# Four message-passing layers of a graph network over nodes and edges

A Trainium2 kernel in raw Bass, and a series of changes to it. Each change is traced through the code, then its result is given.

The kernel runs four graph layers, each with an edge phase (`edges0` to `edges3`) and node phases, over 100000 edges and 6250 nodes. In the last two edge phases the edges are taken four rows at a time: the sync engine loads attributes, the vector engine builds one-hot matrices in the 16 slots of `oh`, and the tensor engine multiplies them with messages into PSUM banks, which the vector engine adds into per-block accumulators. The scalar engine copies transposes out of PSUM and applies the activations. Every engine walks the same quads as a software pipeline, and counting semaphores such as `agg_done`, `pre_done` and `msg_done` order it against the others. `barrier` separates phases by having five engines drain and count `phase_end`.

## The inputs

The reference program's inputs, by name, type and shape:

~~~text
x: float32 [6250, 128]
src: int32 [100000]
dst: int32 [100000]
edge_attr_4: float32 [100000, 4]
edge_attr_64: float32 [100000, 64]
edge_attr_8: float32 [100000, 8]
edge_weight: float32 [100000]
node_vec1: float32 [6250, 1]
L0_gnn_W: float32 [128, 128]
L0_gnn_gamma: float32 [128]
L0_gnn_beta: float32 [128]
L1_gnn_W_msg: float32 [128, 128]
L1_gnn_b_msg: float32 [128]
L1_gnn_W_upd: float32 [128, 128]
L1_gnn_b_upd: float32 [128]
L2_gnn_w1: float32 [320, 128]
L2_gnn_b1: float32 [128]
L2_gnn_w2: float32 [128, 128]
L2_gnn_b2: float32 [128]
L2_gnn_wg: float32 [320, 128]
L2_gnn_bg: float32 [128]
L2_gnn_wu: float32 [256, 128]
L2_gnn_bu: float32 [128]
L3_gnn_w_lin1_s: float32 [32, 32]
L3_gnn_w_lin1_v: float32 [32, 32]
L3_gnn_fc_w1: float32 [8, 64]
L3_gnn_fc_w2: float32 [64, 128]
L3_gnn_w_lin2_s: float32 [64, 32]
L3_gnn_w_lin2_v: float32 [64, 32]
~~~

## The kernel

This version passes the check below. Parts that the changes do not touch are left out, as marked.

~~~python
from contextlib import ExitStack
import concourse.bass as bass
from concourse import mybir
ALU = mybir.AluOpType
ACT = mybir.ActivationFunctionType
F32 = mybir.dt.float32
I32 = mybir.dt.int32
BF16 = mybir.dt.bfloat16
AX = mybir.AxisListType
P = 128
N = 6250
E = 100000
D = 128
NB = (N + P - 1) // P
NBT = NB + 1
ROWS = (E + P - 1) // P
EPAD = ROWS * P
RING = 16
GROUP = RING // 2
CHUNKS = (ROWS + NB - 1 + P - 1) // P
ITEMS = (ROWS + NB - 1 + RING - 1) // RING * RING
META = CHUNKS * P
LEAD = 32
NOWHERE = NBT * P + 512
EP, EC = 125, E // 125
COPIES = 4
EPS = 1e-5
MUL = 32
SILU_NORM = 1.6791767923989418
L3W = 320
BIGW = NBT * 512
QUADS = ITEMS // 4
assert ITEMS <= META and EP * EC == E and NBT % 2 == 0 and QUADS % 8 == 0
def gnn_layers(nc, x, src, dst, edge_attr_4, edge_attr_64, edge_attr_8, edge_weight,
               W0, gamma, beta, Wmsg, bmsg, Wupd, bupd, w1, b1, w2, b2, wg, bg, wu, bu,
               wl1s, wl1v, fc1, fc2, wl2s, wl2v, out):
    with ExitStack() as ctx:
        ctx.enter_context(nc.allow_non_contiguous_dma(reason="single columns and interleaved weights, once each"))
        def sb(name, shape, dt=F32):
            return ctx.enter_context(nc.sbuf_tensor(name, shape, dt))
        def sem(name):
            return ctx.enter_context(nc.semaphore(name))
        def dram(name, shape, dt=F32):
            return nc.dram_tensor(name, shape, dt, kind="Internal").ap()
# ... lines 45 to 50 left out
        X = sb("X", [P, NBT, D])
# ... lines 52 to 62 left out
        G = sb("G", [P, RING, 256])
# ... lines 64 to 67 left out
        tri, iota_p, icol = sb("tri", [P, P]), sb("iota_p", [P, 1]), sb("icol", [P, CHUNKS])
        bn_raw = sb("bn_raw", [P, NBT, 6])
        ln = sb("ln", [P, 5, NBT])
        MEAN, HALF, VAR, RSTD, NMR = range(5)
        deg, rdeg = sb("deg", [P, NBT]), sb("rdeg", [P, NBT])
        W0T, WmT, WuT = sb("W0T", [P, P]), sb("WmT", [P, P]), sb("WuT", [P, P])
        WPQ, We2, w2s, wus = sb("WPQ", [P, 512]), sb("We2", [P, 256]), sb("w2s", [P, P]), sb("wus", [P, 2, P])
        Wl1, Wl2 = sb("Wl1", [P, P]), sb("Wl2", [P, 3, P])
        bias3 = sb("bias3", [3, 4 * P + 512], BF16)
        b2_quad = sb("b2_quad", [3, 4 * P], BF16)
        BR_MSG, BR_UPD, BR_B2, BR_BU, BR_Q = 0, P, 2 * P, 3 * P, 4 * P
        dup, spare = sb("dup", [P, RING]), sb("spare", [P, RING])
        WORK = 7040
        work = sb("work", [P, WORK])
        def view(at, shape):
            n = 1
            for d in shape:
                n *= d
            assert at + n <= WORK
            v = work[:, at:at + n]
            if len(shape) == 2:
                return v.rearrange("p (a b) -> p a b", b=shape[1])
            if len(shape) == 3:
                return v.rearrange("p (a b c) -> p a b c", b=shape[1], c=shape[2])
            return v
        pre_s, sg = view(0, [4, 256]), view(1024, [8, 256])
        sil, silT = view(3072, [4, 128]), view(3584, [4, 128])
        msg, ohT = view(4096, [4, L3W]), view(5376, [4, 128])
        aT, a12 = view(5888, [4, 128]), view(6400, [RING, 12])
        w_it, to_spare = view(5888, [META]), view(1024 + 2048, [META])
        gam, bet, bn = view(6784, [D]), view(6912, [D]), view(0, [4, D])
        pre2, sg2 = view(0, [4, 256]), view(1024, [2, 4, 128])
        sil2, silT2, msg2 = view(3072, [4, 128]), view(3584, [4, 128]), view(4096, [2, 4, 128])
        ohT2 = view(5120, [256]).bitcast(BF16).rearrange("p (a b) -> p a b", b=128)
        eT2 = view(5376, [2, 128])
        a64 = view(5632, [8, 64])
        rq = view(6144, [2, 256])
        spare3 = big[:, NBT * L3W:BIGW]
        fc1q = spare3[0:32, 0:256].rearrange("p (a b) -> p a b", b=P)
        fc2q = spare3[:, 256:512]
        pr3 = spare3[:, 512:2560].rearrange("p (s j c t f) -> p s j c t f", s=2, j=4, c=2, t=4)
# ... lines 109 to 117 left out
        setup_at = [16000]
        def setup(shape, dt=F32):
            n = 1
            for d in shape[1:]:
                n *= d
            v = big[0:shape[0], setup_at[0]:setup_at[0] + n]
            setup_at[0] += n
            v = v if dt is F32 else v.bitcast(dt)
            return v if len(shape) == 2 else v.rearrange("p (a b) -> p a b", b=shape[2])
        wraw, dup_junk = setup([P, 3, P]), view(3968, [P])
        cnt = setup([P, NB + 3])
        S = setup([P, NB + 3])
        Si = setup([P, 2, NB + 3], I32)
        pl = setup([P, 6, NB + 1])
        it_b, it_a = setup([P, CHUNKS]), setup([P, CHUNKS])
        it_ai, it_off = setup([P, CHUNKS], I32), setup([P, CHUNKS])
        flag = setup([1, 1], I32)
        s_f, s_i = sb("s_f", [P, 8]), sb("s_i", [P, 4], I32)
        s_bb = setup([P, P])
# ... lines 137 to 139 left out
        bank = [ctx.enter_context(nc.psum_tensor(f"bank{i}", [P, 512], F32)) for i in range(8)]
# ... lines 141 to 156 left out
        bias_split, bias_in, q_hi, q_step = sem("bias_split"), sem("bias_in"), sem("q_hi"), sem("q_step")
        stored = [sem(f"stored{k}") for k in range(2)]
        out_done = sem("out_done")
        def Phase(name, names):
            return {n: sem(f"{name}_{n}") for n in names.split()}
        scattered = [sem(f"scattered{k}") for k in range(COPIES)]
        zeroed, sums_in = sem("zeroed"), sem("sums_in")
        EDGE = [Phase("l0", "idx_ready oh_ready t_done ev_done row_done w_done same_ready dup_done spare_done sum_done out_ready"),
                Phase("l1", "oh_ready agg_done acc_done"),
                Phase("l2", "oh_ready t_done ev_done pre_done add_done sil_done gate_done "
                            "t2_done ev2_done m_done msg_done agg_done acc_done"),
                Phase("l3", "oh_ready t_done ev_done h_done hid_done w_done "
                            "prod_done vec_done es_done agg_done acc_done")]
        pre = Phase("pre", "stat ln_ready rstd_ready h_ready t_done tT_ready mm_done evac")
        POST = [Phase("post0", "s z a"),
                Phase("post1", "s h_ready a_ready t_done tT_ready mm_done final"),
                Phase("post2", "s a h_ready a_ready t_done tT_ready mm_done sig_done final"),
                Phase("post3", "a_ready t_done tT_ready mm_done final")]
        barrier_no = {}
        def barrier(eng):
            n = barrier_no[eng] = barrier_no.get(eng, 0) + 1
            eng.drain().then_inc(phase_end, 1)
            eng.wait_ge(phase_end, 5 * n)
        def held(eng, s, value):
            eng.wait_ge(s, value)
            eng.sem_inc(gate, 1)
        def edge_steps(eng, depth, top, body):
            top(0)
            for k in range(RING):
                body(k, k, 0, lambda lag: k >= lag)
            with eng.Fori(RING, ITEMS, RING) as turn:
                top(turn)
                for k in range(RING):
                    body(turn + k, k, turn, lambda lag: True)
            top(ITEMS)
            for k in range(depth):
                body(ITEMS + k, k, ITEMS, lambda lag: k < lag)
        def dma_value(per_item, before, turn, k, lag):
            uses = (turn if per_item == 16 else turn * (per_item // 16))
            return uses + before + per_item * ((k - lag) // RING + 1)
        G_USES = 16 * (ITEMS // RING)
        A_BEFORE = {0: 0, 3: 16 * (ITEMS // RING)}
# ... lines 199 to 212 left out
        def landed(each, ring, q, k, lag):
            if isinstance(q, int):
                return each * ((q - lag) // ring + 1)
            return (q - k) * (each // ring) + each * ((k - lag) // ring + 1)
        def block_steps(eng, depth, body):
            for b in range(4):
                body(b, b % 2, lambda lag: b >= lag)
            with eng.Fori(2, NBT // 2) as pair:
                body(pair * 2, 0, lambda lag: True)
                body(pair * 2 + 1, 1, lambda lag: True)
            for b in range(NBT, NBT + depth):
                body(b, b % 2, lambda lag: b - NBT < lag)
        def at(a, b):
            return a[:, bass.ds(b, 1), :].rearrange("p o f -> p (o f)")
# ... lines 227 to 248 left out
        N_LOADS = 2 + len(loads)
        block = ctx.enter_context(nc.Block())
        @block.sync
        def _(sp):
# ... lines 253 to 259 left out
                sp.dma_start(to, of).then_inc(weights_in, 16)
            sp.wait_ge(blocks_ready, 1)
            sp.dma_start(blk_i[:, :].rearrange("(p c) o -> p (c o)", p=EP), blk_ids).then_inc(blocks_out, 16)
            sp.dma_start(blk_f[:, :].rearrange("(p c) o -> p (c o)", p=EP), blk_floats[:, 0:EC]).then_inc(blocks_out, 16)
            sp.wait_ge(blocks_ready, 2)
            sp.dma_start(bin_next, s_f[0:64, 5:6]).then_inc(blocks_out, 16)
            sp.wait_ge(bias_split, 1)
            for q in range(3):
                sp.dma_start(bias3[q:q + 1, :], br_p[0:1, q, :]).then_inc(bias_in, 16)
                for j in range(4):
                    sp.dma_start(b2_quad[q:q + 1, j * P:(j + 1) * P], br_p[0:1, q, BR_B2:BR_B2 + P]).then_inc(bias_in, 16)
            sp.wait_ge(bias_in, 15 * 16)
            barrier(sp)
            def store_table(layer, before):
                u, wid = NBT * layer, table[layer].shape[1]
                def body(b, s, live):
                    sp.wait_ge(pre["evac"], b + (1 + u))
                    sp.dma_start(table[layer][bass.ds(b * P, P), :], out_s[:, s, 0:wid]).then_inc(stored[s], 16)
                block_steps(sp, 0, body)
                for s in range(2):
                    sp.wait_ge(stored[s], before + 16 * (NBT // 2))
                barrier(sp)
# ... lines 282 to 285 left out
                def top(turn):
                    sp.load(regs, row_row[0:1, bass.ds(turn + LEAD, RING)])
                def load(k, turn):
                    r = sp.snap(regs[k], min_val=0, max_val=ROWS - 1)
                    sp.dma_start(src_b[:, k, :], e_src[bass.ds(r * P, P), :].rearrange("e o -> (o e)").partition_broadcast(P)
                                 ).then_inc(attr_in[k], 16)
# ... lines 292 to 302 left out
                def top(item):
                    sp.load(regs, row_row[0:1, bass.ds(item + LEAD, RING)])
                def body(q, k, live):
                    if live(2):
                        held(sp, ph["t_done"], q - 1)
                    for j in range(4):
                        r = sp.snap(regs[k % 4 * 4 + j], min_val=0, max_val=ROWS - 1)
                        sp.dma_start(a64[:, k % 2 * 4 + j, :], e_a64[bass.ds(r * P, P), :]).then_inc(attr2[k % 2], 16)
# ... lines 311 to 314 left out
                def top(item):
                    sp.load(regs, row_row[0:1, bass.ds(item + LEAD, RING)])
                def body(q, k, live):
                    if live(8):
                        held(sp, ph["vec_done"], q - 7)
                        held(sp, ph["es_done"], q - 7)
                    for j in range(4):
                        r = sp.snap(regs[k % 4 * 4 + j], min_val=0, max_val=ROWS - 1)
                        sp.dma_start(a8q[:, k, j, :], e_a8[bass.ds(r * P, P), :]).then_inc(attr3[k], 16)
                        sp.dma_start(a4q[:, k, j, :], e_a4[bass.ds(r * P, P), :]).then_inc(attr3[k], 16)
                quad_steps(sp, 0, top, body, 8)
            def load_fc():
                sp.wait_ge(fc_zero, 1)
                for j in range(4):
                    sp.dma_start(fc1q[8 * j:8 * j + 8, j // 2, 64 * (j % 2):64 * (j % 2) + 64], fc1).then_inc(fc_in, 16)
                for h in range(2):
                    sp.dma_start(fc2q[64 * h:64 * h + 64, 128 * h:128 * h + 128], fc2).then_inc(fc_in, 16)
            for layer in range(4):
                if layer == 3:
# ... lines 334 to 394 left out
            def tails():
                for to, of in ((e_src, s_i[0:TN, 0:1]), (e_dst, s_i[0:TN, 1:2]), (e_w, s_f[0:TN, 0:1]),
                               (e_a4, s_64[0:TN, 0:4]), (e_a8, s_64[0:TN, 0:8]), (e_a64, s_64[0:TN, 0:64])):
                    pool.dma_start(to[T0:EPAD, :], of).then_inc(small_copied, 16)
# ... lines 399 to 468 left out
            def scatter(turn, k, i, uses):
                if k % GROUP == 0:
                    held(pool, ph["idx_ready"], uses[0])
                held(pool, ph["out_ready"], i + 1)
                held(pool, scattered[k % COPIES], uses[1])
                pool.indirect_dma_start(sums[k % COPIES], bass.IndirectOffsetOnAxis(ap=idx[:, k:k + 1], axis=0),
                                        z_out[:, k, :], None, compute_op=ALU.add).then_inc(scattered[k % COPIES], 16)
# ... lines 476 to 500 left out
        def _(pe):
# ... lines 502 to 552 left out
                def body(q, k, live):
                    if live(1):
                        o = (k - 1) % 2
                        pe.wait_ge(quad_in[0][(k - 1) % 4], landed(64, 4, q, k, 1))
                        if live(1 + 2):
                            pe.wait_ge(ph["acc_done"], 4 * q - 8)
                        pe.wait_ge(ph["oh_ready"], q)
                        for j in range(4):
                            n = (k - 1) % 4 * 4 + j
                            mm = t.matmul(bank[4 * o + j][:, 0:wid], oh[:, n, :], G[:, n, 0:wid], start=True, stop=True)
                        mm.then_inc(ph["agg_done"], 1)
                quad_steps(pe, 1, lambda item: None, body, 4)
                barrier(pe)
            def edges0():
                ph = EDGE[0]
                regs = [pe.alloc_register(f"zblk{k}") for k in range(RING)]
                def top(turn):
                    pe.load(regs, blk_row[0:1, bass.ds(turn + (LEAD - 4), RING)])
                def body(n, k, turn, live):
                    if live(1):
                        s = (k - 1) % RING
                        if live(1 + 2):
                            pe.wait_ge(ph["ev_done"], n - 1 - 1)
                        pe.wait_ge(ph["oh_ready"], n - 1 + 1)
                        t.transpose(bank[s % 2][:, 0:P], oh[:, s, :], ident[:]).then_inc(ph["t_done"], 1)
                    if live(4):
                        s = (k - 4) % RING
                        if live(4 + 2):
                            pe.wait_ge(ph["w_done"], n - 4 - 1)
                        pe.wait_ge(ph["ev_done"], n - 4 + 1)
                        b = pe.snap(regs[k], min_val=0, max_val=NB)
                        t.matmul(bank[2 + s % 2][:, 0:P], ohT[:, s % 4, :], at(Tz, b), start=True, stop=True).then_inc(ph["row_done"], 1)
                    if live(5):
                        s = (k - 5) % RING
# ... lines 587 to 589 left out
                        pe.wait_ge(ph["w_done"], n - 5 + 1)
                        t.matmul(bank[4 + s % 2][:, 0:P], same[:, s % 4, :], scaled[:, s % 4, :], start=True, stop=True).then_inc(ph["sum_done"], 1)
                edge_steps(pe, 5, top, body)
                barrier(pe)
            def edges2():
                ph = EDGE[2]
                regs = [pe.alloc_register(f"qblk{k}") for k in range(RING)]
                def top(item):
                    pe.load(regs, blk_row[0:1, bass.ds(item + (LEAD - 4), RING)])
                def body(q, k, live):
                    if live(1):
                        pe.wait_ge(ph["ev_done"], q)
                        if live(2):
                            pe.wait_ge(ph["add_done"], q - 1)
                        for j in range(4):
                            b = pe.snap(regs[k % 4 * 4 + j], min_val=0, max_val=NB)
# ... lines 606 to 609 left out
                            if j % 2 == 1:
                                for i in (j - 1, j):
                                    h = 64 * (i % 2)
                                    mm = t.matmul(bank[1 + i % 2][:, i // 2 * 256:i // 2 * 256 + 256], eT2[h:h + 64, i // 2, :],
                                                  We2[h:h + 64, :], start=False, stop=True)
                        mm.then_inc(ph["pre_done"], 1)
                    if live(2):
                        if live(3):
                            pe.wait_ge(ph["ev2_done"], q - 2)
                        pe.wait_ge(ph["sil_done"], q - 1)
                        for j in range(4):
                            mm = t.transpose(bank[3][:, j * P:(j + 1) * P], sil2[:, j, :], ident[:])
                        mm.then_inc(ph["t2_done"], 1)
                    if live(0):
                        pe.wait_ge(ph["oh_ready"], q + 1)
                        pe.wait_ge(attr2[k % 2], landed(64, 2, q, k, 0))
                        if live(1):
                            pe.wait_ge(ph["ev_done"], q)
                        for j in range(4):
                            t.transpose(bank[0][:, j * P:(j + 1) * P], oh[:, k % 4 * 4 + j, :], ident[:])
                        for j in range(2):
                            mm = t.transpose(bank[4][:, j * P:(j + 1) * P],
                                             a64[:, k % 2 * 4 + 2 * j:k % 2 * 4 + 2 * j + 2, :].rearrange("p a f -> p (a f)"), ident[:])
                        mm.then_inc(ph["t_done"], 1)
                    if live(2):
                        if live(3):
                            pe.wait_ge(ph["msg_done"], q - 2)
                        pe.wait_ge(ph["ev2_done"], q - 1)
                        t.matmul(bank[5][:, :], ones_b[0:3, :], b2_quad[:, :], start=True, stop=False)
                        for j in range(4):
                            mm = t.matmul(bank[5][:, j * P:(j + 1) * P], silT2[:, j, :], w2s[:], start=False, stop=(j == 3))
                        mm.then_inc(ph["m_done"], 1)
                    if live(3):
                        if live(3 + 2):
                            pe.wait_ge(ph["acc_done"], 4 * q - 16)
                        pe.wait_ge(ph["msg_done"], q - 2)
                        for j in range(4):
                            mm = t.matmul(bank[6 + (k - 3) % 2][:, j * P:(j + 1) * P], oh[:, (k - 3) % 4 * 4 + j, :],
                                          msg2[:, (k - 3) % 2, j, :], start=True, stop=True)
                        mm.then_inc(ph["agg_done"], 1)
                quad_steps(pe, 3, top, body, 4)
                barrier(pe)
            def edges3():
                ph = EDGE[3]
                pe.wait_ge(fc_ready, 1)
                def body(q, k, live):
                    if live(1):
                        if live(2):
                            pe.wait_ge(ph["hid_done"], q - 1)
                        pe.wait_ge(ph["ev_done"], q)
                        for h in range(2):
                            mm = t.matmul(bank[1][:, h * P:(h + 1) * P], fc1q[:, h, :], aT3[0:32, (k - 1) % 2, :], start=True, stop=True)
                        mm.then_inc(ph["h_done"], 1)
                    if live(2):
                        if live(4):
                            pe.wait_ge(ph["prod_done"], q - 3)
                        pe.wait_ge(ph["hid_done"], q - 1)
                        for h in range(2):
                            mm = t.matmul(bank[2 + k % 2][:, h * 256:(h + 1) * 256], hid3[:, k % 2, h * P:(h + 1) * P], fc2q[:, :],
                                          start=True, stop=True)
                        mm.then_inc(ph["w_done"], 1)
                    if live(0):
                        if live(1):
                            pe.wait_ge(ph["ev_done"], q)
                        pe.wait_ge(attr3[k % 8], landed(128, 8, q, k, 0))
                        t.transpose(bank[0][0:32, 0:P], a8q[:, k % 8, :, :].rearrange("p a f -> p (a f)"), ident[:]).then_inc(ph["t_done"], 1)
                    if live(4):
                        pe.wait_ge(ph["oh_ready"], q - 3)
                        pe.wait_ge(ph["vec_done"], q - 3)
                        pe.wait_ge(ph["es_done"], q - 3)
                        for j in range(4):
                            if live(5):
                                pe.wait_ge(ph["acc_done"], 4 * q - 19 + j)
                            mm = t.matmul(bank[4 + j][:, 0:L3W], oh[:, k % 4 * 4 + j, :], msg3[:, k % 4, j, :], start=True, stop=True)
                        mm.then_inc(ph["agg_done"], 1)
                quad_steps(pe, 4, lambda item: None, body, 8)
                barrier(pe)
            def node_updates(layer):
# ... lines 688 to 692 left out
                def body(b, s, live):
                    if live(0):
# ... lines 695 to 699 left out
                        for q, (of, c, w, _) in enumerate(parts):
                            mm = t.transpose(bank[s][0:w, q * P:(q + 1) * P], of[:, s, c:c + w], ident[:])
                        mm.then_inc(ph["t_done"], 1)
                    if live(1):
                        o = 1 - s
# ... lines 705 to 715 left out
            def batch_sums():
                for which, of in enumerate((acc[0], big[:, NBT * 128:2 * NBT * 128].rearrange("p (b f) -> p b f", f=128))):
                    pe.wait_ge(POST[0]["s"], 2 + which)
                    for b in range(NB):
                        rows = P if b < NB - 1 else N - (NB - 1) * P
                        mm = t.matmul(bank[which][:, 0:P], ones[0:rows, :], of[0:rows, b, :], start=(b == 0), stop=(b == NB - 1))
                    mm.then_inc(POST[0]["z"], 1)
                barrier(pe)
# ... lines 724 to 731 left out
        def _(act):
            a = nc.scalar
            barrier(act)
            def normed(ph, b, s, reused, release, before=0):
                if reused:
                    act.wait_ge(release, b + (before - 1))
                a.activation(hs[:, s, :], at(X, b), ACT.Relu, scale=ln[:, RSTD, bass.ds(b, 1)],
                             bias=ln[:, NMR, bass.ds(b, 1)]).then_inc(ph["h_ready"], 1)
# ... lines 740 to 762 left out
            def edges1():
                barrier(act)
            def edges0():
                ph = EDGE[0]
                def body(n, k, turn, live):
                    if live(2):
                        s = (k - 2) % RING
                        act.wait_ge(ph["t_done"], n - 2 + 1)
                        if live(2 + 4):
                            act.wait_ge(ph["row_done"], n - 2 - 3)
                        a.activation(ohT[:, s % 4, :], bank[s % 2][:, 0:P], ACT.Copy).then_inc(ph["ev_done"], 1)
                    if live(4):
                        s = (k - 4) % RING
# ... lines 776 to 778 left out
                        a.activation(scaled[:, s % 4, :], bank[2 + s % 2][:, 0:P], ACT.Copy,
                                     scale=w_it[:, bass.ds(n - 4, 1)]).then_inc(ph["w_done"], 1)
                edge_steps(act, 4, lambda turn: None, body)
                barrier(act)
            def edges2():
                ph = EDGE[2]
                def body(q, k, live):
                    if live(2):
                        act.wait_ge(ph["t2_done"], q - 1)
                        if live(3):
                            act.wait_ge(ph["m_done"], q - 2)
                        a.activation(silT2.rearrange("p a b -> p (a b)"), bank[3][:, :], ACT.Copy).then_inc(ph["ev2_done"], 1)
                    if live(1):
                        act.wait_ge(ph["add_done"], q)
                        if live(2):
                            act.wait_ge(ph["t2_done"], q - 1)
                        a.activation(sil2, pre2[:, :, 0:P], ACT.Silu).then_inc(ph["sil_done"], 1)
                        if live(3):
                            act.wait_ge(ph["msg_done"], q - 2)
                        a.activation(sg2[:, (k - 1) % 2, :, :], pre2[:, :, P:2 * P], ACT.Tanh, scale=0.5).then_inc(ph["gate_done"], 1)
                    if live(0):
                        act.wait_ge(ph["t_done"], q + 1)
                        if live(1):
                            act.wait_ge(ph["pre_done"], q)
                        a.activation(ohT2.rearrange("p a b -> p (a b)"), bank[0][:, :], ACT.Copy)
                        a.activation(eT2.rearrange("p a b -> p (a b)"), bank[4][:, 0:256], ACT.Copy).then_inc(ph["ev_done"], 1)
                quad_steps(act, 2, lambda item: None, body, 4)
                barrier(act)
            def edges3():
                ph = EDGE[3]
                def body(q, k, live):
                    if live(0):
                        act.wait_ge(ph["t_done"], q + 1)
                        if live(2):
                            act.wait_ge(ph["h_done"], q - 1)
                        a.activation(aT3[0:32, k % 2, :], bank[0][0:32, 0:P], ACT.Copy).then_inc(ph["ev_done"], 1)
                    if live(1):
                        act.wait_ge(ph["h_done"], q)
                        if live(3):
                            act.wait_ge(ph["w_done"], q - 2)
                        a.activation(hid3[:, (k - 1) % 2, :], bank[1][:, 0:256], ACT.Silu, scale=float(8 ** -0.5)).then_inc(ph["hid_done"], 1)
                    if live(3):
                        act.wait_ge(ph["prod_done"], q - 2)
                        if live(7):
                            act.wait_ge(ph["agg_done"], q - 6)
                        o = k - 3
                        for j in range(4):
                            pr, to = pr3[:, o % 2, j, :, :, :], msg3[:, o % 4, j, :]
                            a.activation(to[:, 0:P], pr[:, 0, :, :].rearrange("p t f -> p (t f)"), ACT.Copy, scale=a4q[:, o % 8, j, 0:1])
                            last = a.activation(to[:, P:P + 64], pr[:, 1, 0:2, :].rearrange("p t f -> p (t f)"), ACT.Copy,
                                                scale=a4q[:, o % 8, j, 1:2])
                        last.then_inc(ph["es_done"], 1)
                quad_steps(act, 3, lambda item: None, body, 8)
                barrier(act)
            def node_updates(layer):
# ... lines 834 to 836 left out
                def body(b, s, live):
                    if live(0):
                        if layer < 3:
                            normed(ph, b, s, live(2), ph["final"] if layer == 1 else ph["t_done"])
                        if live(2):
                            act.wait_ge(ph["t_done"], b - 1)
                        of = acc[layer][:, bass.ds(b, 1), 0:wid].rearrange("p o f -> p (o f)")
                        scale = rdeg[:, bass.ds(b, 1)] if layer == 2 else 1.0
                        a.activation(src_s[:, s, 0:wid], of, ACT.Copy, scale=scale).then_inc(ph["a_ready"], 1)
                    if live(1) and layer == 2:
                        act.wait_ge(ph["mm_done"], b)
                        if live(1 + 2):
                            act.wait_ge(ph["final"], b - 2)
                        a.activation(sg_s[:, 1 - s, :], bank[3 - s][:, 0:P], ACT.Sigmoid).then_inc(ph["sig_done"], 1)
                block_steps(act, 1, body)
                barrier(act)
# ... lines 853 to 862 left out
        def _(dve):
            v = nc.vector
            steps = [0]
            def link(ins):
                steps[0] += 1
                ins.then_inc(dve_step, 1)
                dve.wait_ge(dve_step, steps[0])
# ... lines 870 to 922 left out
            with dve.Else():
                def tile(t, n):
# ... lines 925 to 927 left out
                    v.scalar_tensor_tensor(out=msg[0:n, 0, 0:n], in0=s_bb[0:n, 0:n], scalar=s_f[0:n, 1:2],
                                           in1=tri[0:n, 0:n], op0=ALU.is_equal, op1=ALU.mult).then_inc(sort_go, 1)
                    v.tensor_scalar(msg[0:64, 1, 0:n], s_bb[0:64, 0:n], iota_p[0:64, 0:1], None,
                                    ALU.is_equal).then_inc(sort_go, 1)
# ... lines 932 to 943 left out
                with dve.Fori(1, full) as t:
                    tile(t, P)
                tile(full, E - full * P)
            dve.nop()
            dve.wait_ge(weights_in, 16 * N_LOADS)
            dve.wait_ge(meta_T, 1)
            for k, w in enumerate((W0T, WmT, WuT)):
                v.tensor_copy(w[:], bank[7][:, k * P:(k + 1) * P])
            v.tensor_scalar(Wl1[:], Wl1[:], float(MUL ** -0.5), None, ALU.mult)
            v.tensor_scalar(w2s[:], w2s[:], 0.5, None, ALU.mult)
            link(v.tensor_scalar(br[:, BR_B2:BR_B2 + P], br[:, BR_B2:BR_B2 + P], 0.5, None, ALU.mult))
            link(v.tensor_copy(br_p[0:1, 0, :], br))
            link(v.tensor_tensor(br_r, br, br_p[0:1, 0, :], ALU.subtract))
            link(v.tensor_copy(br_p[0:1, 1, :], br_r))
            v.tensor_tensor(br_p[0:1, 2, :], br_r, br_p[0:1, 1, :], ALU.subtract).then_inc(bias_split, 1)
            link(v.tensor_scalar(Wl2[:], Wl2[:], float(0.25 * (2 * MUL) ** -0.5), None, ALU.mult))
            for rows_, q in ((slice(32, 64), 1), (slice(96, 128), 1), (slice(32, 64), 2)):
                v.tensor_scalar(Wl2[rows_, q, 0:32], Wl2[rows_, q, 0:32], float(3 ** -0.5), None, ALU.mult)
            m_i = big[:, 0:2 * META].bitcast(I32)
            m_w = big[:, 2 * META:3 * META]
# ... lines 964 to 983 left out
            def node_tables(layer):
# ... lines 985 to 998 left out
                v.scalar_tensor_tensor(out=ln[:, NMR, :], in0=ln[:, MEAN, :], scalar=-0.5, in1=ln[:, RSTD, :],
                                       op0=ALU.mult, op1=ALU.mult).then_inc(pre["ln_ready"], 1)
                def body(b, s, live):
                    if live(0):
                        dve.wait_ge(pre["t_done"], b + (1 + u))
                        if live(2):
                            dve.wait_ge(pre["mm_done"], b + (u - 1))
# ... lines 1006 to 1017 left out
                barrier(dve)
            def onehot4(ph, q, k):
                v.tensor_tensor(oh[:, k % 4 * 4:k % 4 * 4 + 4, :], iota[:].unsqueeze(1).broadcast_to([P, 4, P]),
                                rel_it[:, bass.ds(q * 4, 4)].unsqueeze(2).broadcast_to([P, 4, P]),
                                ALU.is_equal).then_inc(ph["oh_ready"], 1)
            def block_regs(layer):
                return [dve.alloc_register(f"ablk{layer}_{k}") for k in range(RING)]
            def add_item(layer, reg, ps, before):
                b = dve.snap(reg, min_val=0, max_val=NB)
                to = at(acc[layer], b)
                if before is not None:
                    dve.wait_ge(EDGE[layer]["acc_done"], before)
                v.tensor_tensor(to, ps, to, ALU.add).then_inc(EDGE[layer]["acc_done"], 1)
            def edges1():
                ph, wid = EDGE[1], acc[1].shape[2]
                regs = block_regs(1)
                def top(item):
                    dve.load(regs, blk_row[0:1, bass.ds(item + (LEAD - 8), RING)])
                def body(q, k, live):
                    if live(0):
                        if live(4):
                            dve.wait_ge(ph["agg_done"], q - 3)
                        onehot4(ph, q, k)
                    if live(2):
                        dve.wait_ge(ph["agg_done"], q - 1)
                        for j in range(4):
                            add_item(1, regs[k % 4 * 4 + j], bank[k % 2 * 4 + j][:, 0:wid], 4 * q - 8 + j if live(3) or j else None)
                quad_steps(dve, 2, top, body, 4)
                barrier(dve)
            def edges0():
# ... lines 1048 to 1050 left out
                def body(n, k, turn, live):
                    if live(0):
                        if live(RING):
                            dve.wait_ge(ph["t_done"], n - RING + 1)
                        v.tensor_scalar(oh[:, k, :], iota[:], rel_it[:, bass.ds(n, 1)], None,
                                        ALU.is_equal).then_inc(ph["oh_ready"], 1)
                    if live(1):
                        s = (k - 1) % RING
# ... lines 1059 to 1076 left out
                    if live(2):
                        s = (k - 2) % RING
                        dve.wait_ge(ph["dup_done"], n - 2 + 1)
                        v.scalar_tensor_tensor(out=spare[:, s:s + 1], in0=dup[:, s:s + 1], scalar=0.0,
                                               in1=to_spare[:, bass.ds(n - 2, 1)], op0=ALU.is_gt,
                                               op1=ALU.mult).then_inc(ph["spare_done"], 1)
                    if k % GROUP == 1 and (not isinstance(n, int) or 1 < n <= ITEMS + 1):
                        h = ((k - 1) // GROUP - 1) % 2
# ... lines 1085 to 1093 left out
            def edges2():
                ph = EDGE[2]
                regs = block_regs(2)
                def top(item):
                    dve.load(regs, blk_row[0:1, bass.ds(item + (LEAD - 16), RING)])
                def body(q, k, live):
                    if live(4):
                        dve.wait_ge(ph["agg_done"], q - 3)
                        for j in range(4):
                            add_item(2, regs[k % 4 * 4 + j], bank[6 + k % 2][:, j * P:(j + 1) * P],
                                     4 * q - 16 + j if live(5) or j else None)
                    if isinstance(q, int) and q == 0:
                        onehot4(ph, 0, 0)
                    if live(1):
                        p = (k - 1) % 4 * 4
                        dve.wait_ge(ph["pre_done"], q)
                        dve.wait_ge(quad_in[1][(k - 1) % 4], landed(64, 4, q, k, 1))
                        if live(2):
                            dve.wait_ge(ph["gate_done"], q - 1)
                        for j in range(2):
                            last = v.tensor_tensor(pre2[:, j::2, :], bank[1 + j][:, :].rearrange("p (a f) -> p a f", f=256),
                                                   G[:, p + j:p + 4:2, :], ALU.add)
                        last.then_inc(ph["add_done"], 1)
                    if live(2):
                        dve.wait_ge(ph["m_done"], q - 1)
                        if live(4):
                            dve.wait_ge(ph["agg_done"], q - 3)
                        dve.wait_ge(ph["gate_done"], q - 1)
                        v.scalar_tensor_tensor(out=msg2[:, k % 2, :, :], in0=sg2[:, k % 2, :, :], scalar=1.0,
                                               in1=bank[5][:, :].rearrange("p (a f) -> p a f", f=P),
                                               op0=ALU.add, op1=ALU.mult).then_inc(ph["msg_done"], 1)
                    if live(0) and not (isinstance(q, int) and q == QUADS - 1):
                        if live(3):
                            dve.wait_ge(ph["agg_done"], q - 2)
                        onehot4(ph, q + 1, k + 1)
                quad_steps(dve, 4, top, body, 4)
                barrier(dve)
            def edges3():
                ph = EDGE[3]
                regs = block_regs(3)
                dve.wait_ge(fc_in, 96)
                v.tensor_scalar(fc2q, fc2q, float(SILU_NORM / 8.0), None, ALU.mult).then_inc(fc_ready, 1)
                def top(item):
                    dve.load(regs, blk_row[0:1, bass.ds(item + (LEAD - 20), RING)])
                def body(q, k, live):
                    def add(j):
                        add_item(3, regs[k % 4 * 4 + j], bank[4 + j][:, 0:L3W], 4 * q - 20 + j if live(6) or j else None)
                    o = k - 3
                    pr = pr3[:, o % 2, :, :, :, :]
                    w = bank[2 + o % 2][:, :].rearrange("p (j c f) -> p j c f", j=4, f=MUL)
                    g4 = G[:, o % 4 * 4:o % 4 * 4 + 4, :]
                    ev = a4q[:, o % 8, :, 2:4].unsqueeze(3).broadcast_to([P, 4, 2, MUL])
                    to = msg3[:, o % 4, :, P:L3W].rearrange("p j (i t f) -> p j i t f", i=3, t=2)
                    if live(5):
                        dve.wait_ge(ph["agg_done"], q - 4)
                        add(0)
                    if live(3):
                        dve.wait_ge(ph["w_done"], q - 2)
                        dve.wait_ge(quad_in[2][o % 4], landed(64, 4, q, k, 3))
                        if live(5):
                            dve.wait_ge(ph["es_done"], q - 4)
                        v.tensor_tensor(pr[:, :, :, 0, :], w[:, :, 0:2, :], g4[:, :, 0:MUL].unsqueeze(2).broadcast_to([P, 4, 2, MUL]), ALU.mult)
                    if live(5):
                        add(1)
                    if live(3):
                        vecs = g4[:, :, MUL:P].rearrange("p j (i f) -> p j i f", f=MUL)
                        for c in range(2):
                            last = v.tensor_tensor(pr[:, :, c, 1:4, :], w[:, :, 2 + c, :].unsqueeze(2).broadcast_to([P, 4, 3, MUL]),
                                                   vecs, ALU.mult)
                        last.then_inc(ph["prod_done"], 1)
                    if live(5):
                        add(2)
                    if live(1):
                        onehot4(ph, q - 1, k - 1)
                    if live(3):
                        dve.wait_ge(ph["prod_done"], q - 2)
                        v.tensor_tensor(to[:, :, 1:3, 0, :], pr[:, :, 1, 0, :].unsqueeze(2).broadcast_to([P, 4, 2, MUL]), ev, ALU.mult)
                    if live(5):
                        add(3)
                    if live(3):
                        v.tensor_tensor(to[:, :, 1:3, 1, :], pr[:, :, 1, 2:4, :], ev, ALU.mult).then_inc(ph["vec_done"], 1)
                quad_steps(dve, 5, top, body, 8)
                barrier(dve)
            def node_updates(layer):
# ... lines 1178 to 1184 left out
                def body(b, s, live):
                    if live(0):
                        dve.wait_ge(ph["t_done"], b + 1)
                        if live(2):
                            dve.wait_ge(ph["mm_done"], b - 1)
# ... lines 1190 to 1194 left out
                    if live(1):
# ... lines 1196 to 1204 left out
                        elif layer == 2:
                            dve.wait_ge(ph["sig_done"], b)
                            v.tensor_tensor(sg_s[:, o, :], ps, sg_s[:, o, :], ALU.mult).then_inc(ph["s"], 1)
                            dve.wait_ge(ph["s"], b)
                            v.tensor_tensor(xb, xb, sg_s[:, o, :], ALU.add).then_inc(ph["final"], 1)
# ... lines 1210 to 1213 left out
            def batch_norm():
# ... lines 1215 to 1227 left out
                link(v.tensor_tensor(z, z, wide(bn[:, 0, :]), ALU.subtract))
                v.tensor_tensor(sq, z, z, ALU.mult).then_inc(ph["s"], 1)
                dve.wait_ge(ph["z"], 2)
                v.tensor_scalar(bn[:, 1, :], bank[1][:, 0:P], 1.0 / N, EPS, ALU.mult, ALU.add).then_inc(ph["s"], 1)
                dve.wait_ge(ph["a"], 1)
                link(v.reciprocal(bn[:, 3, :], bn[:, 2, :]))
# ... lines 1234 to 1249 left out
_INS = ["x", "src", "dst", "edge_attr_4", "edge_attr_64", "edge_attr_8", "edge_weight",
# ... lines 1251 to 1253 left out
_OUTS = [((N, D), "float32")]
def kernel(**inputs):
# ... lines 1256 to 1261 left out
    for name in _INS:
        a = _np.ascontiguousarray(inputs[name])
        arrays[f"in_{name}_dram"] = a
        args.append(nc.dram_tensor(f"in_{name}_dram", a.shape, _mybir.dt.from_np(a.dtype), kind="ExternalInput").ap())
    for i, (shape, dtype) in enumerate(_OUTS):
        dt = _mybir.dt.from_np(_np.dtype(dtype))
        args.append(nc.dram_tensor(f"out_{i}_dram", shape, dt, kind="ExternalOutput").ap())
# ... lines 1269 to 1272 left out
~~~

## The check

Each version is built for the chip and then run in the instruction-level simulator with its race detector on. The run must end, and the outputs must be finite and agree with the reference within bounds. A version can fail by a data race (a PSUM bank conflict among them), a semaphore race, a deadlock, NaN or inf, wrong values, a read of memory that it has not written, or a refusal by the build. The simulator fills memory that was never written with NaN and refuses most reads of bytes that still belong to an earlier tile.

## Change 1, to the kernel above

~~~diff
--- before.py
+++ after.py
@@ -1131,7 +1131,6 @@
             def edges3():
                 ph = EDGE[3]
                 regs = block_regs(3)
-                dve.wait_ge(fc_in, 96)
                 v.tensor_scalar(fc2q, fc2q, float(SILU_NORM / 8.0), None, ALU.mult).then_inc(fc_ready, 1)
                 def top(item):
                     dve.load(regs, blk_row[0:1, bass.ds(item + (LEAD - 20), RING)])
@@ -1163,8 +1162,10 @@
                         last.then_inc(ph["prod_done"], 1)
                     if live(5):
                         add(2)
-                    if live(1):
-                        onehot4(ph, q - 1, k - 1)
+                    if live(0):
+                        if live(4):
+                            dve.wait_ge(ph["agg_done"], q - 4 if live(5) else 1)
+                        onehot4(ph, q, k)
                     if live(3):
                         dve.wait_ge(ph["prod_done"], q - 2)
                         v.tensor_tensor(to[:, :, 1:3, 0, :], pr[:, :, 1, 0, :].unsqueeze(2).broadcast_to([P, 4, 2, MUL]), ev, ALU.mult)
~~~

The change removes the vector engine's wait on fc_in before it scales fc2q, and in edges3 builds each quad's one-hot in its own step with a new wait on agg_done. Two things are to be checked: whether every load into fc1q and fc2q has landed before the scaling and fc_ready, and whether onehot4 rewrites an oh slot only after the matmuls of the quad four earlier have read it.

`load_fc` starts four DMAs into `fc1q` and two into `fc2q`, each with `.then_inc(fc_in, 16)`, 96 in all, and ends without a wait. The vector engine's `edges3` now scales `fc2q` and raises `fc_ready` with no wait on `fc_in`, and before its loop the tensor engine waits only for `fc_ready`. None of these functions waits for the increments. DMA increments that nothing waits for are judged when the program ends; the `oh` slots break earlier, inside the loop.

In step q the tensor engine's `live(4)` block reads the four slots of quad q - 4, and its last matmul brings `agg_done` to q - 3. `onehot4(ph, q, k)` rewrites those slots, so it needs q - 3. Step 4 waits for 1, which is enough. Step 5 takes `q - 4`, again 1, but rewrites slots 4 to 7, which quad 1 reads before `agg_done` becomes 2. The matmul with `j` = 3 even waits for `acc_done` 4 * 5 - 19 + 3 = 4, which `add(3)` raises after this `onehot4`. The write to `oh` races with quad 1's matmuls.

Verdict: it fails with a data race.

Result: the version failed with a data race.

~~~text
RaceCondition: Single-core race (core 0)
WRITE(oh) without proper synchronization with prior op READ(oh) which is PE instruction #11774, but this WRITE is only synchronized with PE instructions through #11768.
Prior Instruction I-13652 :  PE Matmult wait:S[l3_acc_done]>=1 out=[dt.float32@bank4_set:[[512, 128], [1, 320]]] in=[dt.float32@big_set+19840:[[25600, 128], [1, 320]], dt.float32@oh_set+512:[[2048, 128], [1, 128]]] start_tensor_calc=True stop_tensor_calc=True tile_size=(128, 128) tile_position=(0, 0) 
Current Instruction I-18395 : DVE TensorTensor wait:S[l3_agg_done]>=1 out=[dt.float32@oh_set+512:[[2048, 128], [1, 512]]] in=[dt.float32@iota_set:[[128, 128], [0, 4], [1, 128]], dt.float32@rel_it_set+20:[[896, 128], [1, 4], [0, 128]]] op=AluOpType.is_equal  update:S[l3_oh_ready]++1
~~~

## Change 2, to the kernel above

~~~diff
--- before.py
+++ after.py
@@ -266,9 +266,7 @@
             sp.wait_ge(bias_split, 1)
             for q in range(3):
                 sp.dma_start(bias3[q:q + 1, :], br_p[0:1, q, :]).then_inc(bias_in, 16)
-                for j in range(4):
-                    sp.dma_start(b2_quad[q:q + 1, j * P:(j + 1) * P], br_p[0:1, q, BR_B2:BR_B2 + P]).then_inc(bias_in, 16)
-            sp.wait_ge(bias_in, 15 * 16)
+            sp.wait_ge(bias_in, 48)
             barrier(sp)
             def store_table(layer, before):
                 u, wid = NBT * layer, table[layer].shape[1]
@@ -635,9 +633,9 @@
                         if live(3):
                             pe.wait_ge(ph["msg_done"], q - 2)
                         pe.wait_ge(ph["ev2_done"], q - 1)
-                        t.matmul(bank[5][:, :], ones_b[0:3, :], b2_quad[:, :], start=True, stop=False)
                         for j in range(4):
-                            mm = t.matmul(bank[5][:, j * P:(j + 1) * P], silT2[:, j, :], w2s[:], start=False, stop=(j == 3))
+                            t.matmul(bank[5][:, j * P:(j + 1) * P], silT2[:, j, :], w2s[:], start=True, stop=False)
+                            mm = t.matmul(bank[5][:, j * P:(j + 1) * P], ones_b[0:3, :], bias3[:, BR_B2:BR_B2 + P], start=False, stop=True)
                         mm.then_inc(ph["m_done"], 1)
                     if live(3):
                         if live(3 + 2):
~~~

The change drops the loads into b2_quad, lowers the bias_in wait to 48, and adds the bias from bias3 to each 128-column slice of bank[5] after that slice's silT2 product. Two things are to be checked: whether bias_in reaching 48 means all three rows of bias3 have landed, and whether each start=True matmul leaves the finished sums in the other slices of bank[5] intact.

The loop over `q` now starts three DMAs, one row of `bias3` each, and each adds 16 to `bias_in`. Their sum is 48, so the wait for 48 asks for every increment that these DMAs can give, and all three rows have landed when it passes. `barrier(sp)` comes after it, and each engine's barrier waits for all five. The loads of `b2_quad` go together with the matmul that read it.

`bank[5]` is 512 float32 columns, one bank of 2 KiB, in four slices of 128. The Trainium skill's PSUM page says that a first matmul clears the accumulate bits of the whole bank but not its data. For each `j` the `silT2` product overwrites slice `j` and sets its bits, and the bias matmul, next with `start=False`, adds there. The following `start=True` clears those bits, but no later matmul of the quad addresses slice `j`, so its sum stays. Matmuls finish in program order, so `m_done` on the eighth covers all four slices.

Verdict: it passes the check.

Result: the version passed the check.

## Change 3, to the kernel above

~~~diff
--- before.py
+++ after.py
@@ -1109,7 +1109,7 @@
                         dve.wait_ge(ph["pre_done"], q)
                         dve.wait_ge(quad_in[1][(k - 1) % 4], landed(64, 4, q, k, 1))
                         if live(2):
-                            dve.wait_ge(ph["gate_done"], q - 1)
+                            dve.wait_ge(ph["sil_done"], q - 1)
                         for j in range(2):
                             last = v.tensor_tensor(pre2[:, j::2, :], bank[1 + j][:, :].rearrange("p (a f) -> p a f", f=256),
                                                    G[:, p + j:p + 4:2, :], ALU.add)
~~~

The change makes the vector engine wait on sil_done instead of gate_done before it writes the next quad's sums into pre2 in edges2. Two things are to be checked: whether the Tanh activation has finished reading the gate half of pre2 before the tensor_tensor rewrites it, and whether sg2 is complete for a quad when the product into msg2 reads it.

In step q the vector engine writes quad q - 1 into `pre2`, so Tanh must have read quad q - 2. The scalar engine runs that Tanh in the `live(1)` block of its step q - 1. The `live(0)` block of the same step comes later and ends with the Copy into `eT2` that brings `ev_done` to q. The Trainium skill calls the ScalarE queue strict FIFO, so `ev_done` q stands behind the Tanh. The tensor engine passes `pe.wait_ge(ph["ev_done"], q)` before the matmuls that bring `pre_done` to q, and `dve.wait_ge(ph["pre_done"], q)` still stands above the changed line. For q = 5, Tanh of quad 3 precedes `ev_done` 5, which precedes `pre_done` 5. The gate half has been read.

The product into `msg2` handles quad q - 2 and keeps its own `dve.wait_ge(ph["gate_done"], q - 1)`, the count that this quad's Tanh raises. It reads slot `k % 2`, the one written for quad q - 2. The next Tanh on that slot, in step q + 1, waits for `msg_done` q - 1, which this product raises. `sg2` is complete and stays so.

Verdict: it passes the check.

Result: the version passed the check.

## Change 4, to the kernel above

~~~diff
--- before.py
+++ after.py
@@ -635,9 +635,9 @@
                         if live(3):
                             pe.wait_ge(ph["msg_done"], q - 2)
                         pe.wait_ge(ph["ev2_done"], q - 1)
-                        t.matmul(bank[5][:, :], ones_b[0:3, :], b2_quad[:, :], start=True, stop=False)
                         for j in range(4):
-                            mm = t.matmul(bank[5][:, j * P:(j + 1) * P], silT2[:, j, :], w2s[:], start=False, stop=(j == 3))
+                            t.matmul(bank[5][:, j * P:(j + 1) * P], silT2[:, j, :], w2s[:], start=True, stop=False)
+                            mm = t.matmul(bank[5][:, j * P:(j + 1) * P], ones_b[0:3, :], bias3[:, BR_B2:BR_B2 + P], start=False, stop=True)
                         mm.then_inc(ph["m_done"], 1)
                     if live(3):
                         if live(3 + 2):
~~~

The change replaces the single bias matmul from b2_quad over all of bank[5] with one bias matmul from bias3 per slice, issued after that slice's silT2 product, and leaves the b2_quad loads in place. Two things are to be checked: whether start=True on one slice of bank[5] preserves the sums of the others, and whether bias3[:, BR_B2:BR_B2 + P] holds the same values as each quarter of b2_quad.

In `edges2` the tensor engine now issues eight matmuls per quad into `bank[5]`, two for each slice of 128 columns. A matmul with `start=True` clears the accumulate bits of the whole 2 KiB bank, leaves the data, and overwrites only its own columns. For slice `j` the `silT2` product overwrites and sets the bits, and the bias matmul right behind it has `start=False` and adds. The product for slice `j + 1` clears the bits of slice `j`, yet nothing in this quad writes slice `j` again, so its finished sum remains. Matmuls complete in program order, and `m_done` sits on the last one.

Row q of `bias3` is loaded from `br_p[0:1, q, :]`, so its columns from `BR_B2` = 256 up to 384 hold `br_p[0:1, q, BR_B2:BR_B2 + P]`. That expression is also the source of each quarter of `b2_quad` in row q. The three rows times `ones_b[0:3, :]` therefore add the same bias. The wait `15 * 16` covers all fifteen DMAs, so `bias3` has landed, and loads that nothing reads do no harm.

Verdict: it passes the check.

Result: the version passed the check.

## Change 5, on top of change 2

~~~diff
--- before.py
+++ after.py
@@ -74,7 +74,6 @@
         WPQ, We2, w2s, wus = sb("WPQ", [P, 512]), sb("We2", [P, 256]), sb("w2s", [P, P]), sb("wus", [P, 2, P])
         Wl1, Wl2 = sb("Wl1", [P, P]), sb("Wl2", [P, 3, P])
         bias3 = sb("bias3", [3, 4 * P + 512], BF16)
-        b2_quad = sb("b2_quad", [3, 4 * P], BF16)
         BR_MSG, BR_UPD, BR_B2, BR_BU, BR_Q = 0, P, 2 * P, 3 * P, 4 * P
         dup, spare = sb("dup", [P, RING]), sb("spare", [P, RING])
         WORK = 7040
@@ -96,7 +95,7 @@
         aT, a12 = view(5888, [4, 128]), view(6400, [RING, 12])
         w_it, to_spare = view(5888, [META]), view(1024 + 2048, [META])
         gam, bet, bn = view(6784, [D]), view(6912, [D]), view(0, [4, D])
-        pre2, sg2 = view(0, [4, 256]), view(1024, [2, 4, 128])
+        pre2, sg2 = view(0, [4, 256]), view(1024, [2, 4, 256])
         sil2, silT2, msg2 = view(3072, [4, 128]), view(3584, [4, 128]), view(4096, [2, 4, 128])
         ohT2 = view(5120, [256]).bitcast(BF16).rearrange("p (a b) -> p a b", b=128)
         eT2 = view(5376, [2, 128])
@@ -124,7 +123,7 @@
             setup_at[0] += n
             v = v if dt is F32 else v.bitcast(dt)
             return v if len(shape) == 2 else v.rearrange("p (a b) -> p a b", b=shape[2])
-        wraw, dup_junk = setup([P, 3, P]), view(3968, [P])
+        wraw, dup_junk = setup([P, 3, P]), sb("dup_junk", [P, P])
         cnt = setup([P, NB + 3])
         S = setup([P, NB + 3])
         Si = setup([P, 2, NB + 3], I32)
@@ -163,7 +162,7 @@
         zeroed, sums_in = sem("zeroed"), sem("sums_in")
         EDGE = [Phase("l0", "idx_ready oh_ready t_done ev_done row_done w_done same_ready dup_done spare_done sum_done out_ready"),
                 Phase("l1", "oh_ready agg_done acc_done"),
-                Phase("l2", "oh_ready t_done ev_done pre_done add_done sil_done gate_done "
+                Phase("l2", "oh_ready t_done ev_done pre_done add_done sig_done sil_done "
                             "t2_done ev2_done m_done msg_done agg_done acc_done"),
                 Phase("l3", "oh_ready t_done ev_done h_done hid_done w_done "
                             "prod_done vec_done es_done agg_done acc_done")]
@@ -788,12 +787,9 @@
                         a.activation(silT2.rearrange("p a b -> p (a b)"), bank[3][:, :], ACT.Copy).then_inc(ph["ev2_done"], 1)
                     if live(1):
                         act.wait_ge(ph["add_done"], q)
-                        if live(2):
-                            act.wait_ge(ph["t2_done"], q - 1)
-                        a.activation(sil2, pre2[:, :, 0:P], ACT.Silu).then_inc(ph["sil_done"], 1)
                         if live(3):
                             act.wait_ge(ph["msg_done"], q - 2)
-                        a.activation(sg2[:, (k - 1) % 2, :, :], pre2[:, :, P:2 * P], ACT.Tanh, scale=0.5).then_inc(ph["gate_done"], 1)
+                        a.activation(sg2[:, (k - 1) % 2, :, :], pre2, ACT.Sigmoid).then_inc(ph["sig_done"], 1)
                     if live(0):
                         act.wait_ge(ph["t_done"], q + 1)
                         if live(1):
@@ -948,8 +944,6 @@
             for k, w in enumerate((W0T, WmT, WuT)):
                 v.tensor_copy(w[:], bank[7][:, k * P:(k + 1) * P])
             v.tensor_scalar(Wl1[:], Wl1[:], float(MUL ** -0.5), None, ALU.mult)
-            v.tensor_scalar(w2s[:], w2s[:], 0.5, None, ALU.mult)
-            link(v.tensor_scalar(br[:, BR_B2:BR_B2 + P], br[:, BR_B2:BR_B2 + P], 0.5, None, ALU.mult))
             link(v.tensor_copy(br_p[0:1, 0, :], br))
             link(v.tensor_tensor(br_r, br, br_p[0:1, 0, :], ALU.subtract))
             link(v.tensor_copy(br_p[0:1, 1, :], br_r))
@@ -1107,19 +1101,21 @@
                         dve.wait_ge(ph["pre_done"], q)
                         dve.wait_ge(quad_in[1][(k - 1) % 4], landed(64, 4, q, k, 1))
                         if live(2):
-                            dve.wait_ge(ph["gate_done"], q - 1)
+                            dve.wait_ge(ph["sil_done"], q - 1)
                         for j in range(2):
                             last = v.tensor_tensor(pre2[:, j::2, :], bank[1 + j][:, :].rearrange("p (a f) -> p a f", f=256),
                                                    G[:, p + j:p + 4:2, :], ALU.add)
                         last.then_inc(ph["add_done"], 1)
+                        dve.wait_ge(ph["sig_done"], q)
+                        if live(2):
+                            dve.wait_ge(ph["t2_done"], q - 1)
+                        v.tensor_tensor(sil2, pre2[:, :, 0:P], sg2[:, (k - 1) % 2, :, 0:P], ALU.mult).then_inc(ph["sil_done"], 1)
                     if live(2):
                         dve.wait_ge(ph["m_done"], q - 1)
                         if live(4):
                             dve.wait_ge(ph["agg_done"], q - 3)
-                        dve.wait_ge(ph["gate_done"], q - 1)
-                        v.scalar_tensor_tensor(out=msg2[:, k % 2, :, :], in0=sg2[:, k % 2, :, :], scalar=1.0,
-                                               in1=bank[5][:, :].rearrange("p (a f) -> p a f", f=P),
-                                               op0=ALU.add, op1=ALU.mult).then_inc(ph["msg_done"], 1)
+                        v.tensor_tensor(msg2[:, k % 2, :, :], bank[5][:, :].rearrange("p (a f) -> p a f", f=P),
+                                        sg2[:, k % 2, :, P:2 * P], ALU.mult).then_inc(ph["msg_done"], 1)
                     if live(0) and not (isinstance(q, int) and q == QUADS - 1):
                         if live(3):
                             dve.wait_ge(ph["agg_done"], q - 2)
~~~

The change replaces Silu and Tanh in edges2 with one Sigmoid into a wider sg2, moves the sil2 product to the vector engine, drops the 0.5 scalings and b2_quad, and gives dup_junk its own buffer. Two things are to be checked: whether the waits on add_done, sig_done, sil_done and t2_done form no cycle, and whether each sg2 slot stays unchanged until the msg2 product has read it.

In step q the vector engine waits for `pre_done` q, writes `pre2`, raises `add_done` to q, and only then waits for `sig_done` q and `t2_done` q - 1. Sigmoid needs `add_done` q and `msg_done` q - 2, the latter from the vector engine's step q - 1. The `silT2` copy ahead of it needs `m_done` q - 2, from the tensor engine's step q - 1, and `t2_done` q - 1, which the tensor engine raises after `sil_done` q - 1 and `ev2_done` q - 2, both from step q - 1. `pre_done` q needs `ev_done` q and `add_done` q - 1, also from step q - 1. Each of these waits leads backwards, so no cycle closes.

Sigmoid puts quad q - 1 into `sg2` slot (q - 1) % 2. `sil2` reads it behind `sig_done` q, and `msg2` reads it in step q + 1. The slot's next Sigmoid, in step q + 2, waits for `msg_done` q, which that product raises. `sg2` ends at column 3072, where `sil2` begins.

Since 1 + tanh(x/2) is twice sigmoid(x), dropping the 0.5 scalings keeps the values. `b2_quad` frees 1024 bytes per partition and `dup_junk` takes 512.

Verdict: it passes the check.

Result: the version passed the check.

## Change 6, on top of change 5

~~~diff
--- before.py
+++ after.py
@@ -1125,7 +1125,6 @@
             def edges3():
                 ph = EDGE[3]
                 regs = block_regs(3)
-                dve.wait_ge(fc_in, 96)
                 v.tensor_scalar(fc2q, fc2q, float(SILU_NORM / 8.0), None, ALU.mult).then_inc(fc_ready, 1)
                 def top(item):
                     dve.load(regs, blk_row[0:1, bass.ds(item + (LEAD - 20), RING)])
@@ -1157,8 +1156,10 @@
                         last.then_inc(ph["prod_done"], 1)
                     if live(5):
                         add(2)
-                    if live(1):
-                        onehot4(ph, q - 1, k - 1)
+                    if live(0):
+                        if live(4):
+                            dve.wait_ge(ph["agg_done"], q - 4 if live(5) else 1)
+                        onehot4(ph, q, k)
                     if live(3):
                         dve.wait_ge(ph["prod_done"], q - 2)
                         v.tensor_tensor(to[:, :, 1:3, 0, :], pr[:, :, 1, 0, :].unsqueeze(2).broadcast_to([P, 4, 2, MUL]), ev, ALU.mult)
~~~

The change removes the fc_in wait ahead of the fc2q scaling in edges3 and builds each quad's one-hot one step earlier, behind a wait on agg_done. Two things are to be checked: whether the awaited agg_done value covers the last matmul that reads the oh slot being rewritten, and whether the loads into fc1q and fc2q have landed before the scaling and fc_ready.

`onehot4` fills four slots of `oh` from `k % 4 * 4`, so quads four apart share slots. The tensor engine reads quad m in its step m + 4, and only the fourth matmul carries `.then_inc(ph["agg_done"], 1)`, so the covering count is m + 1. Rewriting for quad q needs q - 3. At q = 4 the new wait is 1, as needed. At q = 5 `live(5)` holds and the wait is `q - 4` = 1, where 2 is needed. The other waits on the tensor engine in that step, `agg_done` 1 and `w_done` 3, reach only into its step 4, while quad 1's matmuls stand in step 5. The first of them waits for `acc_done` 1, which `add(0)` has just raised; the last waits for 4, which `add(3)` raises after the rewrite. Slots 4 to 7 of `oh` are written before quad 1 is sure to have read them, and slot 7 before it can have been read.

The six loads of `load_fc` bring `fc_in` to 96, and the scaling and `fc_ready` no longer wait for it. That second fault leaves increments unwaited, which is judged at the program's end, after the race on `oh`.

Verdict: it fails with a data race.

Result: the version failed with a data race.

~~~text
RaceCondition: Single-core race (core 0)
WRITE(oh) without proper synchronization with prior op READ(oh) which is PE instruction #12398, but this WRITE is only synchronized with PE instructions through #12392.
Prior Instruction I-13676 :  PE Matmult wait:S[l3_acc_done]>=1 out=[dt.float32@bank4_set:[[512, 128], [1, 320]]] in=[dt.float32@big_set+19840:[[25600, 128], [1, 320]], dt.float32@oh_set+512:[[2048, 128], [1, 128]]] start_tensor_calc=True stop_tensor_calc=True tile_size=(128, 128) tile_position=(0, 0) 
Current Instruction I-18416 : DVE TensorTensor wait:S[l3_agg_done]>=1 out=[dt.float32@oh_set+512:[[2048, 128], [1, 512]]] in=[dt.float32@iota_set:[[128, 128], [0, 4], [1, 128]], dt.float32@rel_it_set+20:[[896, 128], [1, 4], [0, 128]]] op=AluOpType.is_equal  update:S[l3_oh_ready]++1
~~~
